# A change to a kernel

A Trainium2 kernel in raw Bass. Each change is traced through the code before it is run; then its result is given, and at the end why.

## The inputs

The reference program's inputs, by name, type and shape:

~~~text
x: float32 [4, 512, 256]
cond_1024: float32 [4, 256]
L0_cond_adaln_mamba_w: float32 [256, 768]
L0_cond_adaln_mamba_b: float32 [768]
L0_cond_adaln_mlp_w: float32 [256, 768]
L0_cond_adaln_mlp_b: float32 [768]
L0_cond_mlp_w1: float32 [256, 512]
L0_cond_mlp_w2: float32 [256, 512]
L0_cond_mlp_w3: float32 [512, 256]
L0_cond_fwd_in_w: float32 [256, 1024]
L0_cond_fwd_xproj_w: float32 [512, 640]
L0_cond_fwd_dt_bias: float32 [512]
L0_cond_fwd_A_log: float32 [512, 64]
L0_cond_fwd_D: float32 [512]
L0_cond_fwd_out_w: float32 [512, 256]
L0_cond_bwd_in_w: float32 [256, 1024]
L0_cond_bwd_xproj_w: float32 [512, 640]
L0_cond_bwd_dt_bias: float32 [512]
L0_cond_bwd_A_log: float32 [512, 64]
L0_cond_bwd_D: float32 [512]
L0_cond_bwd_out_w: float32 [512, 256]
L1_cond_mat_qkv_w: float32 [768, 256]
L1_cond_q_bias: float32 [256]
L1_cond_v_bias: float32 [256]
L1_cond_scale_mul: float32 [1, 16, 1, 1]
L1_cond_proj_w: float32 [256, 256]
L1_cond_proj_b: float32 [256]
L1_cond_ada_w: float32 [1536, 256]
L1_cond_ada_b: float32 [1536]
L1_cond_fc1_w: float32 [1024, 256]
L1_cond_fc1_b: float32 [1024]
L1_cond_fc2_w: float32 [256, 1024]
L1_cond_fc2_b: float32 [256]
~~~

## The kernel

This version passes the check below. Parts that the changes do not touch are left out, as marked.

~~~python
from contextlib import ExitStack
import concourse.bass as bass
from concourse import mybir
F32 = mybir.dt.float32
BF16 = mybir.dt.bfloat16
ALU = mybir.AluOpType
ACT = mybir.ActivationFunctionType
AX = mybir.AxisListType
P = 128
B = 4
L = 512
D = 256
DI = 512
NS = 64
HID = 512
FF = 1024
H = 16
HD = D // H
TT = L // P
KD = D // P
KI = DI // P
KH = HID // P
KF = FF // P
LANE = 32
HG = P // LANE
NG = H // HG
VW = HD + 1
RING = 4
CREDIT = RING + 1
EPS_MAMBA = 1e-5
EPS_LN = 1e-6
EPS_NORM = 1e-12
MAX_SCALE_MUL = 4.605170185988092
SHIFT, SCALE = 0, 1
GATE_MAMBA, GATE_MLP, GAMMA1, GAMMA2 = range(4)
Q_BIAS, V_BIAS, PROJ_B, FC2_B = range(4)
INPUTS = {
# ... lines 38 to 59 left out
def build(nc, inp, out):
    ctx = ExitStack()
    with ctx:
        def sb(name, shape, dtype=F32):
            return ctx.enter_context(nc.sbuf_tensor(name, shape, dtype))
        def sem(name):
            return ctx.enter_context(nc.semaphore(name))
        ident = sb("ident", [P, P])
        ident_bf = sb("ident_bf", [P, P], BF16)
        cond = sb("cond", [P, KD, B])
        silu_cond = sb("silu_cond", [P, KD, B])
        mod_b = sb("mod_b", [P, 4, 2, KD])
        mod = sb("mod", [P, 4, 2, KD, B])
        gate = sb("gate", [P, B, 4, D])
        in_w0 = sb("in_w0", [P, KD, 2 * DI])
# ... lines 75 to 84 left out
        a_neg = sb("a_neg", [P, 2, KI, NS])
# ... lines 86 to 108 left out
        h_t = sb("h_t", [P, KD, L])
        xs = sb("xs", [P, KI, L])
        silu_z = sb("silu_z", [P, KI, L])
        dt = sb("dt", [P, KI, L])
        dtx = sb("dtx", [P, KI, L])
        bc_rest = sb("bc_rest", [P, L])
        bc_parts = sb("bc_parts", [P, 3, L], BF16)
        y_gated = sb("y_gated", [P, 2, KI, L])
        scan_in = sb("scan_in", [P, 2 * RING, L])
        decay = scan_in[:, 0:RING, :]
        inflow = scan_in[:, RING:2 * RING, :]
        state = sb("state", [P, RING, L])
        c_rows = sb("c_rows", [P, 2, L])
# ... lines 122 to 129 left out
        v_ones = sb("v_ones", [P, TT, H, VW])
        qk_pad = scan_in[:, :, :].rearrange("p r l -> p (r l)").rearrange("p (t g c) -> p t g c", t=TT, g=2 * NG)
        norm_sq = sb("norm_sq", [P, TT, 2 * H])
        norm = sb("norm", [P, TT, 2 * H])
        norm_max = sb("norm_max", [P, TT, 2 * H])
        norm_inv = sb("norm_inv", [P, TT, 2 * H])
        q_t = dt[:, :, :]
        k_t = dtx[:, :, :]
        row_max = sb("row_max", [P, 2, TT])
        neg_max = sb("neg_max", [P, 2, TT])
        probs = y_gated[:, 0, :, :]
        probs_t = y_gated[:, 1, :, :]
        sum_inv = sb("sum_inv", [P, 2, TT])
        o_rows = state[:, 0:2, :].rearrange("p r l -> p (r l)").rearrange("p (t d) -> p t d", d=D)
        o_t = state[:, 2:2 + KD, :]
        biased = dt[:, 0:2, :].rearrange("p r l -> p (r l)").rearrange("p (t d) -> p t d", d=D)
        silu_a = log_part[:, :, :]
        ab = xs[:, :, :]
        gelu_h = y_gated[:, :, :, :].rearrange("p a k l -> p (a k) l")
        banks = [ctx.enter_context(nc.psum_tensor(f"bank{i}", [P, 512], F32)) for i in range(8)]
        first_loaded = sem("first_loaded")
        ssm_loaded = sem("ssm_loaded")
# ... lines 152 to 160 left out
        ident_ready = sem("ident_ready")
        ones_ready = sem("ones_ready")
        pads_ready = sem("pads_ready")
        diag_ready = sem("diag_ready")
# ... lines 165 to 186 left out
        dt_abs = sem("dt_abs")
        dt_exp = sem("dt_exp")
        dt_log = sem("dt_log")
        dt_ready = sem("dt_ready")
        dtx_ready = sem("dtx_ready")
        bc_ready = sem("bc_ready")
        bc_spread = sem("bc_spread")
        c_copied = sem("c_copied")
        decay_ready = sem("decay_ready")
        inflow_ready = sem("inflow_ready")
        scanned = sem("scanned")
        read_out = sem("read_out")
        summed = sem("summed")
# ... lines 200 to 221 left out
        neg_ready = sem("neg_ready")
        probs_ready = sem("probs_ready")
        probs_turned = sem("probs_turned")
        probs_t_even = sem("probs_t_even")
        probs_t_odd = sem("probs_t_odd")
        pv_mm = sem("pv_mm")
        sum_inv_ready = sem("sum_inv_ready")
        o_ready = sem("o_ready")
# ... lines 230 to 233 left out
        FIRST = ["cond", "mod_w", "mod_b", "gate_w", "gate_b"]
        SSM = ["in_w1", "xproj_w1", "dt_b", "a_log", "d_skip", "out_w"]
        REST = ["w3", "qkv_w", "row_b", "scale_mul", "proj_w", "fc1_b", "fc2_w"]
# ... lines 237 to 239 left out
        ROWS = ("gate_b", "row_b", "scale_mul")
        def load(eng, name, signal):
            if name[-1] in "01":
                src = inp[name[:-1]][int(name[-1])]
            else:
                src = inp[name].partition_broadcast(P) if name in ROWS else inp[name]
            if name == "scale_mul":
                src = inp[name][0, :].partition_broadcast(P)
            eng.dma_start(home[name], src).then_inc(signal, 16)
        RES = 4
# ... lines 250 to 254 left out
        def _(sp):
            sp.sem_inc(out_stored, 16)
            for name in FIRST:
                load(sp, name, first_loaded)
            sp.dma_start(x_in[:], x_rows[0]).then_inc(x_loaded, 16)
            load(sp, "in_w0", in0_loaded)
            load(sp, "xproj_w0", xproj0_loaded)
            for name in SSM:
                load(sp, name, ssm_loaded)
            for name in REST:
                load(sp, name, rest_loaded)
            def turns(b, last):
                sp.wait_ge(xproj_mm, b * 2 * (KI + 1) + KI + 1)
                load(sp, "w12", w12_loaded)
                sp.dma_start(fc1_w[:], inp["fc1_w"]).then_inc(fc1_loaded, 16)
                if not last:
                    sp.wait_ge(res_ready, (b * RES + 1) * 2)
                    sp.dma_start(x_in[:], x_rows[b + 1]).then_inc(x_loaded, 16)
                    sp.wait_ge(mlp_mm, (b + 1) * 2 * KH)
                    load(sp, "xproj_w0", xproj0_loaded)
                    sp.wait_ge(fc1_mm, (b + 1) * KF)
                    load(sp, "in_w0", in0_loaded)
                sp.wait_ge(res_ready, (b * RES + RES) * 2)
                sp.dma_start(out_rows[b], x_out[:]).then_inc(out_stored, 16)
            with sp.Fori(0, B - 1) as b:
                turns(b, False)
            turns(B - 1, True)
            sp.wait_ge(out_stored, 16 * (B + 1))
        @block.gpsimd
        def _(pool):
            pool.memset(ident[:], 0.0).then_inc(ident_zero, 1)
            pool.memset(v_ones[:], 1.0).then_inc(ones_ready, 1)
            pool.wait_ge(ident_zero, 1)
            pool.affine_select(out=ident[:], in_=ident[:], compare_op=ALU.not_equal, fill=1.0, base=0,
                               pattern=[[-1, P]], channel_multiplier=1).then_inc(ident_ready, 1)
            pool.wait_ge(ident_ready, 1)
            pool.tensor_copy(ident_bf[:], ident[:]).then_inc(ident_ready, 1)
            pool.wait_ge(ssm_loaded, 16 * len(SSM))
            for d in range(2):
                for k in range(KI):
                    pool.tensor_scalar(d_diag[:, d, k, :], ident[:], d_skip[:, d, k:k + 1], None,
                                       ALU.mult).then_inc(diag_ready, 1)
            pool.sem_inc(read_out, CREDIT)
            with pool.Fori(0, B) as b:
                for d in range(2):
                    n = b * 2 + d
                    for k in range(KI):
                        pool.wait_ge(dt_ready, n * KI + k + 1)
                        pool.tensor_tensor(dtx[:, k, :], dt[:, k, :], xs[:, k, :], ALU.mult).then_inc(dtx_ready, 1)
                    pool.wait_ge(dtx_ready, (n + 1) * KI)
                    pool.sem_inc(wait_over, 1)
                    with pool.Fori(0, NS // 2) as i:
                        for j in range(2):
                            row = n * NS + i * 2 + j
                            pool.wait_ge(c_copied, row + 1 + 2)
                            for k in range(KI):
                                pool.wait_ge(scanned, row * KI + k + 1 + CREDIT)
                                pool.wait_ge(summed, (n + row) * KI + k + 1)
                                pool.tensor_tensor(readout[:, k, :], state[:, k, :], c_rows[:, j, :],
                                                   ALU.mult).then_inc(read_out, 1)
                pool.wait_ge(y_ready, (b + 1) * 2 * KI)
                pool.sem_inc(wait_over, 1)
                pool.memset(qk_pad[:], 0.0).then_inc(pads_ready, 1)
                for t in range(TT):
                    pool.wait_ge(qk_ready, b * TT + t + 1)
                    pool.tensor_tensor(qk_sq[:, t, :], qk[:, t, :], qk[:, t, :], ALU.mult).then_inc(sq_ready, 1)
        @block.scalar
        def _(act):
            act.wait_ge(first_loaded, 16 * len(FIRST))
            act.activation(silu_cond[:], cond[:], ACT.Silu).then_inc(cond_ready, 1)
            act.wait_ge(ssm_loaded, 16 * len(SSM))
            act.activation(a_exp[:], a_log[:], ACT.Exp).then_inc(a_exp_done, 1)
            act.wait_ge(cap_ready, 1)
            act.activation(q_scale[:], scale_cap[:], ACT.Exp).then_inc(q_scale_ready, 1)
            def ln(b, i):
                n = b * 4 + i
                act.wait_ge(ln_var, n + 1)
                act.activation(std[:], var_eps[:], ACT.Sqrt).then_inc(ln_std, 1)
                act.wait_ge(ln_turned, n + 1)
                act.activation(h_t[:, 1, :], banks[1][:], ACT.Identity, bias=mod[:, i, SHIFT, 1, bass.ds(b, 1)],
                               scale=mod[:, i, SCALE, 1, bass.ds(b, 1)]).then_inc(ln_ready, 1)
            act.sem_inc(c_copied, 2)
            act.wait_ge(mod_ready, 2)
            act.wait_ge(gate_ready, 4 * B)
            act.wait_ge(a_ready, 1)
            a_pairs = a_neg[:].rearrange("p d k (i j) -> p d k i j", j=2)
            with act.Fori(0, B) as b:
                ln(b, 0)
                for d in range(2):
                    n = b * 2 + d
                    for m in range(2 * KI):
                        act.wait_ge(in_mm, n * 2 * KI + m + 1)
                        to = xs[:, m, :] if m < KI else silu_z[:, m - KI, :]
                        act.activation(to, banks[m][:], ACT.Silu).then_inc(in_ready, 1)
                    for k in range(KI):
                        act.wait_ge(dt_relu, n * KI + k + 1)
                        act.activation(log_part[:, k, :], banks[k][:], ACT.Abs,
                                       bias=dt_b[:, d, k:k + 1]).then_inc(dt_abs, 1)
                    act.wait_ge(dt_abs, (n + 1) * KI)
                    act.activation(log_part[:], log_part[:], ACT.Exp, scale=-1.0).then_inc(dt_exp, 1)
                    act.wait_ge(dt_exp, n + 1)
                    act.activation(log_part[:], log_part[:], ACT.Ln, bias=1.0).then_inc(dt_log, 1)
                    act.wait_ge(dt_ready, (n + 1) * KI)
                    with act.Fori(0, NS // 2) as i:
                        for j in range(2):
                            row = n * NS + i * 2 + j
                            act.wait_ge(bc_spread, row + 1)
                            act.wait_ge(read_out, (row - 1) * KI + CREDIT)
                            act.activation(c_rows[:, j, :], banks[2 + j][:], ACT.Copy).then_inc(c_copied, 1)
                            for k in range(KI):
                                act.wait_ge(scanned, row * KI + k + 1 + CREDIT - RING)
                                act.activation(decay[:, k, :], dt[:, k, :], ACT.Exp,
                                               scale=a_pairs[:, d, k, i, j:j + 1]).then_inc(decay_ready, 1)
                ln(b, 1)
                for m in range(KH):
                    act.wait_ge(mlp_mm, (b * KH + m) * 2 + 1)
                    act.activation(silu_a[:, m, :], banks[m][:], ACT.Silu).then_inc(mlp_silu, 1)
                ln(b, 2)
                act.wait_ge(norm_sq_ready, b + 1)
                act.activation(norm[:], norm_sq[:], ACT.Sqrt).then_inc(norm_ready, 1)
                for i in range(0, 2 * NG, 2):
                    act.wait_ge(qk_turned, b * 2 * NG + i + 1)
                    to = q_t[:, i, :] if i < NG else k_t[:, i - NG, :]
                    act.activation(to, banks[i][:], ACT.Copy).then_inc(qk_t_ready, 1)
                for h in range(H):
                    n = b * H + h
                    act.wait_ge(neg_ready, n + 1)
                    for t in range(TT):
                        act.activation(probs[:, t, :], banks[t][:], ACT.Exp,
                                       bias=neg_max[:, h % 2, t:t + 1]).then_inc(probs_ready, 1)
                    for kt in range(0, TT, 2):
                        act.wait_ge(probs_turned, n * TT + kt + 1)
                        act.activation(probs_t[:, kt, :], banks[4 + kt % 3][:], ACT.Copy).then_inc(probs_t_even, 1)
                act.wait_ge(o_turned, b + 1)
                act.activation(o_t[:, 1, :], banks[1][:], ACT.Copy).then_inc(o_t_ready, 1)
                ln(b, 3)
                for m in range(KF):
                    act.wait_ge(fc1_mm, b * KF + m + 1)
                    act.activation(gelu_h[:, m, :], banks[m][:], ACT.Gelu, bias=fc1_b[:, m:m + 1]).then_inc(fc1_ready, 1)
        @block.tensor
        def _(pe):
            pe.wait_ge(ident_ready, 2)
            pe.wait_ge(first_loaded, 16 * len(FIRST))
            pe.wait_ge(cond_ready, 1)
            for i in range(4):
                c = cond if i < 2 else silu_cond
                for w in range(2):
                    for f in range(KD):
# ... lines 403 to 420 left out
            pe.wait_ge(diag_ready, 2 * KI)
            def ln(b, i):
                n = b * 4 + i
                for t in range(TT):
                    pe.wait_ge(ln_norm, n * TT + t + 1)
                    for f in range(KD):
                        last = pe.transpose(banks[f][:, t * P:(t + 1) * P], x_norm[:, t, f * P:(f + 1) * P], ident[:])
                last.then_inc(ln_turned, 1)
                pe.wait_ge(ln_ready, (n + 1) * KD)
            ident_pairs = ident_bf[:].rearrange("p (i j) -> p i j", j=2)
            def spread(n, i, j):
                row = n * NS + i * 2 + j
                pe.wait_ge(inflow_ready, (row - 1) * KI + CREDIT)
                pe.wait_ge(c_copied, row + 1)
                for to, half in ((j, 0), (2 + j, NS // 2)):
                    for part in range(3):
                        last = pe.matmul(banks[to][:], ident_pairs[:, i + half, j:j + 1].to_broadcast([P, P]),
                                         bc_parts[:, part, :], start=(part == 0), stop=(part == 2))
                last.then_inc(bc_spread, 1)
            def sums(n, s):
                row = n * NS + s
                for k in range(KI):
                    pe.wait_ge(read_out, row * KI + k + 1 + CREDIT)
                    pe.matmul(banks[4 + k][:], ident[:], readout[:, k, :], start=False, stop=True,
                              skip_group_check=True).then_inc(summed, 1)
            def residual_rows(lhs, rhs, steps):
                for t in range(TT):
                    for c in range(steps):
                        last = pe.matmul(banks[t // 2][:, (t % 2) * D:(t % 2 + 1) * D], lhs(c, t), rhs(c),
                                         start=(c == 0), stop=(c == steps - 1))
                    if t % 2:
                        last.then_inc(res_mm, 1)
            with pe.Fori(0, B) as b:
                ln(b, 0)
                for d in range(2):
# ... lines 456 to 466 left out
                    pe.wait_ge(in_ready, (n + 1) * 2 * KI)
                    for m in range(KI + 1):
                        for kc in range(KI):
                            last = pe.matmul(banks[m][:], xproj_w[d][:, kc, m * P:(m + 1) * P], xs[:, kc, :],
                                             start=(kc == 0), stop=(kc == KI - 1))
                        last.then_inc(xproj_mm, 1)
                    pe.wait_ge(bc_ready, (n + 1) * 5)
                    pe.wait_ge(dt_abs, (n + 1) * KI)
                    pe.wait_ge(dt_relu, (n + 1) * KI)
                    for k in range(KI):
                        pe.matmul(banks[4 + k][:], d_diag[:, d, k, :], xs[:, k, :], start=True,
                                  stop=True).then_inc(summed, 1)
                    spread(n, 0, 0)
                    with pe.Fori(0, NS // 2 - 1) as i:
                        spread(n, i, 1)
                        sums(n, i * 2)
                        spread(n, i + 1, 0)
                        sums(n, i * 2 + 1)
                    spread(n, NS // 2 - 1, 1)
                    sums(n, NS - 2)
                    sums(n, NS - 1)
                pe.wait_ge(y_ready, (b + 1) * 2 * KI)
                residual_rows(lambda c, t: y_gated[:, c // KI, c % KI, t * P:(t + 1) * P],
                              lambda c: out_w[:, c // KI, c % KI, :], 2 * KI)
                ln(b, 1)
                pe.wait_ge(rest_loaded, 16 * len(REST))
                pe.wait_ge(w12_loaded, 16 * (b + 1))
# ... lines 494 to 511 left out
                for i in range(2 * NG):
                    for t in range(TT):
                        pe.wait_ge(qk_unit, b * TT + t + 1)
                        last = pe.transpose(banks[i][:, t * P:(t + 1) * P], qk_pad[:, t, i, :], ident[:])
                    last.then_inc(qk_turned, 1)
                pe.wait_ge(qk_t_ready, (b + 1) * 2 * NG)
                def scores(h):
                    a, g = (h % HG) * LANE, h // HG
                    if h:
                        pe.wait_ge(probs_ready, (b * H + h) * TT)
                    for t in range(TT):
                        last = pe.matmul(banks[t][:], q_t[a:a + HD, g, t * P:(t + 1) * P], k_t[a:a + HD, g, :],
                                         start=True, stop=True)
                    last.then_inc(scores_mm, 1)
                def turn(h):
                    pe.wait_ge(probs_ready, (b * H + h + 1) * TT)
                    for kt in range(TT):
                        if kt == 3:
                            pe.wait_ge(probs_t_even, (b * H + h) * 2 + 1)
                        for t in range(TT):
                            last = pe.transpose(banks[4 + kt % 3][:, t * P:(t + 1) * P],
                                                probs[:, t, kt * P:(kt + 1) * P], ident[:])
                        last.then_inc(probs_turned, 1)
                def weigh(h):
                    n = b * H + h
                    at = (h % 2) * TT * VW
                    pe.wait_ge(probs_t_even, (n + 1) * 2)
                    pe.wait_ge(probs_t_odd, (n + 1) * 2)
                    if h:
                        pe.wait_ge(o_ready, n)
                    for t in range(TT):
                        for kt in range(TT):
                            last = pe.matmul(banks[7][:, at + t * VW:at + (t + 1) * VW],
                                             probs_t[:, kt, t * P:(t + 1) * P], v_ones[:, kt, h, :],
                                             start=(kt == 0), stop=(kt == TT - 1))
                    last.then_inc(pv_mm, 1)
                scores(0)
                for h in range(H):
                    turn(h)
                    if h + 1 < H:
                        scores(h + 1)
                    weigh(h)
                pe.wait_ge(o_ready, (b + 1) * H)
                for t in range(TT):
                    for f in range(KD):
                        last = pe.transpose(banks[f][:, t * P:(t + 1) * P], o_rows[:, t, f * P:(f + 1) * P], ident[:])
                last.then_inc(o_turned, 1)
                pe.wait_ge(o_t_ready, (b + 1) * KD)
                residual_rows(lambda c, t: o_t[:, c, t * P:(t + 1) * P], lambda c: proj_w[:, c, :], KD)
# ... lines 561 to 570 left out
        def _(dve):
# ... lines 572 to 578 left out
            one_plus = mod[:, :, SCALE, :, :].rearrange("p i f b -> p i (f b)")
            dve.tensor_scalar(one_plus, one_plus, 1.0, None, ALU.add).then_inc(mod_ready, 2)
            for b in range(B):
                for g in range(4):
# ... lines 583 to 586 left out
            dve.wait_ge(a_exp_done, 1)
            dve.tensor_scalar(a_neg[:], a_exp[:], -1.0, None, ALU.mult).then_inc(a_ready, 1)
            dve.wait_ge(rest_loaded, 16 * len(REST))
            dve.tensor_scalar(scale_cap[:], scale_mul[:], MAX_SCALE_MUL, None, ALU.min).then_inc(cap_ready, 1)
            dve.wait_ge(gate_ready, 4 * B)
            dve.wait_ge(mod_ready, 2)
# ... lines 593 to 595 left out
            dve.sem_inc(scanned, CREDIT)
            def ln(b, i, x, eps):
                n = b * 4 + i
                if i:
                    dve.wait_ge(res_ready, (b * RES + i) * 2)
                for t in range(TT):
                    dve.bn_stats(stats[:, t, :], x[:, t, :]).then_inc(ln_stat, 1)
                dve.wait_ge(ln_stat, (n + 1) * TT)
                dve.sem_inc(wait_over, 1)
                for t in range(TT):
                    dve.bn_aggr(mean_var[:, t, :], stats[:, t, :]).then_inc(ln_aggr, 1)
                dve.wait_ge(ln_aggr, (n + 1) * TT)
                dve.tensor_scalar(var_eps[:], mean_var[:, :, 1], eps, None, ALU.add).then_inc(ln_var, 1)
                dve.wait_ge(ln_std, n + 1)
                dve.reciprocal(rstd[:], std[:]).then_inc(ln_rstd, 1)
                dve.wait_ge(ln_rstd, n + 1)
                for t in range(TT):
                    dve.tensor_scalar(x_norm[:, t, :], x[:, t, :], mean_var[:, t, 0:1], rstd[:, t:t + 1],
                                      ALU.subtract, ALU.mult).then_inc(ln_norm, 1)
                dve.wait_ge(ln_turned, n + 1)
                dve.tensor_scalar(h_t[:, 0, :], banks[0][:], mod[:, i, SCALE, 0, bass.ds(b, 1)], mod[:, i, SHIFT, 0, bass.ds(b, 1)],
                                  ALU.mult, ALU.add).then_inc(ln_ready, 1)
            def residual(b, i, g, bias=None):
                for p in range(2):
                    n = (b * RES + i) * 2 + p
                    tiles = slice(2 * p, 2 * p + 2)
                    dve.wait_ge(res_mm, n + 1)
                    src = banks[p][:].rearrange("p (t d) -> p t d", d=D)
                    if bias is not None:
                        dve.tensor_tensor(biased[:, tiles, :], src, row_b[:, bias:bias + 1, :].to_broadcast([P, 2, D]),
                                          ALU.add).then_inc(res_biased, 1)
                        dve.wait_ge(res_biased, b * 4 + (2 if i == 3 else 0) + p + 1)
                        src = biased[:, tiles, :]
                    dve.tensor_tensor(gated[:, tiles, :], src, gate[:, b, g, :].unsqueeze(1).to_broadcast([P, 2, D]),
                                      ALU.mult).then_inc(res_gated, 1)
                    dve.wait_ge(res_gated, n + 1)
                    dve.tensor_tensor(x_of[i + 1][:, tiles, :], x_of[i][:, tiles, :], gated[:, tiles, :],
                                      ALU.add).then_inc(res_ready, 1)
            with dve.Fori(0, B) as b:
                dve.wait_ge(x_loaded, (b + 1) * 16)
                ln(b, 0, x_in, EPS_MAMBA)
                for d in range(2):
# ... lines 638 to 646 left out
                    dve.wait_ge(bc_ready, n * 5 + 2)
                    dve.tensor_copy(bc_parts[:, 1, :], bc_rest[:]).then_inc(bc_ready, 1)
                    dve.wait_ge(bc_ready, n * 5 + 3)
                    dve.tensor_tensor(bc_rest[:], bc_rest[:], bc_parts[:, 1, :], ALU.subtract).then_inc(bc_ready, 1)
                    dve.wait_ge(bc_ready, n * 5 + 4)
                    dve.tensor_copy(bc_parts[:, 2, :], bc_rest[:]).then_inc(bc_ready, 1)
                    dve.wait_ge(dt_log, n + 1)
                    dve.wait_ge(dt_relu, (n + 1) * KI)
# ... lines 655 to 658 left out
                    time = slice(None, None, -1) if d else slice(None)
                    def inflow_of(row, j, k):
                        dve.tensor_tensor(inflow[:, k, :], dtx[:, k, :], banks[j][:], ALU.mult).then_inc(inflow_ready, 1)
                    def scan(row, k):
                        unit = row * KI + k
                        dve.wait_ge(decay_ready, unit + 1)
                        dve.wait_ge(inflow_ready, unit + 1 + CREDIT)
                        dve.wait_ge(read_out, unit + 1 + CREDIT - RING)
                        dve.tensor_tensor_scan(state[:, k, time], decay[:, k, time], inflow[:, k, time], 0.0,
                                               ALU.mult, ALU.add).then_inc(scanned, 1)
                    with dve.Fori(0, NS // 2) as i:
                        for j in range(2):
# ... lines 671 to 678 left out
                    for k in range(KI):
                        dve.wait_ge(summed, ((n + 1) * (NS + 1) - 1) * KI + k + 1)
                        dve.tensor_tensor(y_gated[:, d, k, :], banks[4 + k][:], silu_z[:, k, :],
                                          ALU.mult).then_inc(y_ready, 1)
                residual(b, 0, GATE_MAMBA)
                ln(b, 1, x_ssm, EPS_MAMBA)
                dve.wait_ge(out_stored, 16 * (b + 1))
                for m in range(KH):
                    dve.wait_ge(mlp_silu, b * KH + m + 1)
                    dve.wait_ge(mlp_mm, (b * KH + m + 1) * 2)
                    dve.tensor_tensor(ab[:, m, :], banks[4 + m][:], silu_a[:, m, :], ALU.mult).then_inc(mlp_ready, 1)
                residual(b, 1, GATE_MLP)
                ln(b, 2, x_mlp, EPS_LN)
# ... lines 692 to 701 left out
                dve.wait_ge(norm_ready, b + 1)
                dve.tensor_scalar(norm_max[:], norm[:], EPS_NORM, None, ALU.max).then_inc(norm_max_ready, 1)
                dve.wait_ge(norm_max_ready, b + 1)
                dve.reciprocal(norm_inv[:], norm_max[:]).then_inc(norm_inv_ready, 1)
                dve.wait_ge(norm_inv_ready, b + 1)
                dve.tensor_tensor(norm_inv[:, :, 0:H], norm_inv[:, :, 0:H],
                                  q_scale[:].unsqueeze(1).to_broadcast([P, TT, H]), ALU.mult).then_inc(q_inv_ready, 1)
                dve.wait_ge(q_inv_ready, b + 1)
                dve.wait_ge(pads_ready, b + 1)
                for t in range(TT):
                    pad = qk_pad[:, t, :, :].rearrange("p g (h e) -> p (g h) e", e=LANE)
                    dve.tensor_tensor(pad[:, :, 0:HD], qk[:, t, :].rearrange("p (h e) -> p h e", e=HD),
                                      norm_inv[:, t, :].unsqueeze(2).to_broadcast([P, 2 * H, HD]),
                                      ALU.mult).then_inc(qk_unit, 1)
                for i in range(1, 2 * NG, 2):
                    dve.wait_ge(qk_turned, b * 2 * NG + i + 1)
                    to = q_t[:, i, :] if i < NG else k_t[:, i - NG, :]
                    dve.tensor_copy(to, banks[i][:]).then_inc(qk_t_ready, 1)
                def maxima(h):
                    n = b * H + h
                    dve.wait_ge(scores_mm, n + 1)
                    for t in range(TT):
                        last = dve.tensor_reduce(row_max[:, h % 2, t:t + 1], banks[t][:], AX.X, ALU.max)
                    last.then_inc(max_ready, 1)
                    dve.wait_ge(max_ready, n + 1)
                    dve.tensor_scalar(neg_max[:, h % 2, :], row_max[:, h % 2, :], -1.0, None, ALU.mult).then_inc(neg_ready, 1)
                def divide(h):
                    n = b * H + h
                    o = banks[7][:, (h % 2) * TT * VW:(h % 2 + 1) * TT * VW].rearrange("p (t e) -> p t e", e=VW)
                    dve.wait_ge(pv_mm, n + 1)
                    dve.reciprocal(sum_inv[:, h % 2, :], o[:, :, HD]).then_inc(sum_inv_ready, 1)
                    dve.wait_ge(sum_inv_ready, n + 1)
                    dve.tensor_tensor(o_rows[:, :, h * HD:(h + 1) * HD], o[:, :, 0:HD],
                                      sum_inv[:, h % 2, :].unsqueeze(2).to_broadcast([P, TT, HD]),
                                      ALU.mult).then_inc(o_ready, 1)
                maxima(0)
                for h in range(H):
                    for kt in range(1, TT, 2):
                        dve.wait_ge(probs_turned, (b * H + h) * TT + kt + 1)
                        dve.tensor_copy(probs_t[:, kt, :], banks[4 + kt % 3][:]).then_inc(probs_t_odd, 1)
                    if h + 1 < H:
                        maxima(h + 1)
                    divide(h)
                dve.wait_ge(o_turned, b + 1)
                dve.tensor_copy(o_t[:, 0, :], banks[0][:]).then_inc(o_t_ready, 1)
                residual(b, 2, GAMMA1, PROJ_B)
                ln(b, 3, x_att, EPS_LN)
                residual(b, 3, GAMMA2, FC2_B)
def kernel(**inputs):
# ... lines 751 to 753 left out
    a = {k: np.asarray(v) for k, v in inputs.items()}
    def cut(w):
        return w.reshape(-1, P, *w.shape[1:]).swapaxes(0, 1)
    mamba_w, mlp_w, ada_w = a["L0_cond_adaln_mamba_w"], a["L0_cond_adaln_mlp_w"], a["L1_cond_ada_w"].T
    mamba_b, mlp_b, ada_b = a["L0_cond_adaln_mamba_b"], a["L0_cond_adaln_mlp_b"], a["L1_cond_ada_b"]
    def col(w, i):
        return w[..., i * D:(i + 1) * D]
    pairs_w = [(col(mamba_w, 0), col(mamba_w, 1)), (col(mlp_w, 0), col(mlp_w, 1)),
# ... lines 762 to 765 left out
    gates_b = [col(mamba_b, 2), col(mlp_b, 2), col(ada_b, 0), col(ada_b, 1)]
    def both(name):
        return np.stack([cut(a[f"L0_cond_{d}_{name}"]) for d in ("fwd", "bwd")], 1)
    laid = {
# ... lines 770 to 793 left out
    for name, shape in INPUTS.items():
        arrays[f"in_{name}"] = np.ascontiguousarray(laid[name]).reshape(shape)
        aps[name] = nc.dram_tensor(f"in_{name}", shape, F32, kind="ExternalInput").ap()
    out = nc.dram_tensor("out", [B, L, D], F32, kind="ExternalOutput").ap()
# ... lines 798 to 801 left out
~~~

## The check

Each version is built for the chip and then run in the instruction-level simulator with its race detector on. The run must end, and the outputs must be finite and agree with the reference within bounds. A version can fail by a data race, a semaphore race, a deadlock, NaN or inf, wrong values, a read of memory that it has not written, or a refusal by the build. The simulator fills memory that was never written with NaN and refuses most reads of bytes that still belong to an earlier tile. The race detector takes semaphore waits and drains, with what follows from them, as order. Queue order serves between TensorE's matmuls and transposes, except in the row-tile case below; on another engine it does not order a compute instruction's write after an earlier compute instruction's read, whatever the distance. It also counts as data races, when nothing orders them, two engines on one PSUM bank and 32-partition quadrant, reads included; two matmuls from different row tiles of one tiling mode into one bank and quadrant; and two Pool instructions in which different Q7 cores both read or both write the same 16 partitions, the cores being counted from each operand's start partition. A wait on an engine's compute instruction covers its earlier compute instructions. Most reads of SBUF or PSUM bytes last written under another tensor's name are refused, padding included.

## Change 1, to the kernel above

~~~diff
--- before.py
+++ after.py
@@ -24,7 +24,10 @@
 LANE = 32
 HG = P // LANE
 NG = H // HG
+STEPS = TT * NG
 VW = HD + 1
+PARTS = 3
+QUAD = 32
 RING = 4
 CREDIT = RING + 1
 EPS_MAMBA = 1e-5
@@ -65,7 +68,7 @@
         def sem(name):
             return ctx.enter_context(nc.semaphore(name))
         ident = sb("ident", [P, P])
-        ident_bf = sb("ident_bf", [P, P], BF16)
+        row_pick = sb("row_pick", [PARTS * QUAD, QUAD], BF16)
         cond = sb("cond", [P, KD, B])
         silu_cond = sb("silu_cond", [P, KD, B])
         mod_b = sb("mod_b", [P, 4, 2, KD])
@@ -112,7 +115,8 @@
         dt = sb("dt", [P, KI, L])
         dtx = sb("dtx", [P, KI, L])
         bc_rest = sb("bc_rest", [P, L])
-        bc_parts = sb("bc_parts", [P, 3, L], BF16)
+        bc_parts = sb("bc_parts", [P, PARTS, L], BF16)
+        bc_stack = sb("bc_stack", [PARTS * QUAD, P // QUAD, L], BF16)
         y_gated = sb("y_gated", [P, 2, KI, L])
         scan_in = sb("scan_in", [P, 2 * RING, L])
         decay = scan_in[:, 0:RING, :]
@@ -135,11 +139,11 @@
         norm_inv = sb("norm_inv", [P, TT, 2 * H])
         q_t = dt[:, :, :]
         k_t = dtx[:, :, :]
-        row_max = sb("row_max", [P, 2, TT])
-        neg_max = sb("neg_max", [P, 2, TT])
+        row_max = sb("row_max", [P, 2, HG])
+        neg_max = sb("neg_max", [P, 2, HG])
         probs = y_gated[:, 0, :, :]
         probs_t = y_gated[:, 1, :, :]
-        sum_inv = sb("sum_inv", [P, 2, TT])
+        sum_inv = sb("sum_inv", [P, 2, HG])
         o_rows = state[:, 0:2, :].rearrange("p r l -> p (r l)").rearrange("p (t d) -> p t d", d=D)
         o_t = state[:, 2:2 + KD, :]
         biased = dt[:, 0:2, :].rearrange("p r l -> p (r l)").rearrange("p (t d) -> p t d", d=D)
@@ -190,6 +194,7 @@
         dt_ready = sem("dt_ready")
         dtx_ready = sem("dtx_ready")
         bc_ready = sem("bc_ready")
+        bc_stacked = sem("bc_stacked")
         bc_spread = sem("bc_spread")
         c_copied = sem("c_copied")
         decay_ready = sem("decay_ready")
@@ -263,10 +268,18 @@
                 load(sp, name, ssm_loaded)
             for name in REST:
                 load(sp, name, rest_loaded)
+            def stack(n):
+                sp.wait_ge(bc_ready, (n + 1) * 5)
+                for q in range(P // QUAD):
+                    for part in range(PARTS):
+                        sp.dma_start(bc_stack[part * QUAD:(part + 1) * QUAD, q, :],
+                                     bc_parts[q * QUAD:(q + 1) * QUAD, part, :]).then_inc(bc_stacked, 16)
             def turns(b, last):
+                stack(b * 2)
                 sp.wait_ge(xproj_mm, b * 2 * (KI + 1) + KI + 1)
                 load(sp, "w12", w12_loaded)
                 sp.dma_start(fc1_w[:], inp["fc1_w"]).then_inc(fc1_loaded, 16)
+                stack(b * 2 + 1)
                 if not last:
                     sp.wait_ge(res_ready, (b * RES + 1) * 2)
                     sp.dma_start(x_in[:], x_rows[b + 1]).then_inc(x_loaded, 16)
@@ -288,7 +301,10 @@
             pool.affine_select(out=ident[:], in_=ident[:], compare_op=ALU.not_equal, fill=1.0, base=0,
                                pattern=[[-1, P]], channel_multiplier=1).then_inc(ident_ready, 1)
             pool.wait_ge(ident_ready, 1)
-            pool.tensor_copy(ident_bf[:], ident[:]).then_inc(ident_ready, 1)
+            for q in range(PARTS):
+                rows = slice(q * QUAD, (q + 1) * QUAD)
+                pool.tensor_copy(row_pick[rows, :], ident[rows, rows]).then_inc(ident_ready, 1)
+                pool.wait_ge(ident_ready, 2 + q)
             pool.wait_ge(ssm_loaded, 16 * len(SSM))
             for d in range(2):
                 for k in range(KI):
@@ -337,7 +353,7 @@
             act.wait_ge(mod_ready, 2)
             act.wait_ge(gate_ready, 4 * B)
             act.wait_ge(a_ready, 1)
-            a_pairs = a_neg[:].rearrange("p d k (i j) -> p d k i j", j=2)
+            a_pairs = a_neg[:].rearrange("p d k (j i) -> p d k j i", j=2)
             with act.Fori(0, B) as b:
                 ln(b, 0)
                 for d in range(2):
@@ -364,7 +380,7 @@
                             for k in range(KI):
                                 act.wait_ge(scanned, row * KI + k + 1 + CREDIT - RING)
                                 act.activation(decay[:, k, :], dt[:, k, :], ACT.Exp,
-                                               scale=a_pairs[:, d, k, i, j:j + 1]).then_inc(decay_ready, 1)
+                                               scale=a_pairs[:, d, k, j, bass.ds(i, 1)]).then_inc(decay_ready, 1)
                 ln(b, 1)
                 for m in range(KH):
                     act.wait_ge(mlp_mm, (b * KH + m) * 2 + 1)
@@ -376,15 +392,15 @@
                     act.wait_ge(qk_turned, b * 2 * NG + i + 1)
                     to = q_t[:, i, :] if i < NG else k_t[:, i - NG, :]
                     act.activation(to, banks[i][:], ACT.Copy).then_inc(qk_t_ready, 1)
-                for h in range(H):
-                    n = b * H + h
+                for u in range(STEPS):
+                    n = b * STEPS + u
                     act.wait_ge(neg_ready, n + 1)
-                    for t in range(TT):
-                        act.activation(probs[:, t, :], banks[t][:], ACT.Exp,
-                                       bias=neg_max[:, h % 2, t:t + 1]).then_inc(probs_ready, 1)
-                    for kt in range(0, TT, 2):
-                        act.wait_ge(probs_turned, n * TT + kt + 1)
-                        act.activation(probs_t[:, kt, :], banks[4 + kt % 3][:], ACT.Copy).then_inc(probs_t_even, 1)
+                    for i in range(HG):
+                        act.activation(probs[:, i, :], banks[i][:], ACT.Exp,
+                                       bias=neg_max[:, u % 2, i:i + 1]).then_inc(probs_ready, 1)
+                    for i in range(0, HG, 2):
+                        act.wait_ge(probs_turned, n * HG + i + 1)
+                        act.activation(probs_t[:, i, :], banks[4 + i % 3][:], ACT.Copy).then_inc(probs_t_even, 1)
                 act.wait_ge(o_turned, b + 1)
                 act.activation(o_t[:, 1, :], banks[1][:], ACT.Copy).then_inc(o_t_ready, 1)
                 ln(b, 3)
@@ -393,7 +409,7 @@
                     act.activation(gelu_h[:, m, :], banks[m][:], ACT.Gelu, bias=fc1_b[:, m:m + 1]).then_inc(fc1_ready, 1)
         @block.tensor
         def _(pe):
-            pe.wait_ge(ident_ready, 2)
+            pe.wait_ge(ident_ready, 1 + PARTS)
             pe.wait_ge(first_loaded, 16 * len(FIRST))
             pe.wait_ge(cond_ready, 1)
             for i in range(4):
@@ -427,19 +443,17 @@
                         last = pe.transpose(banks[f][:, t * P:(t + 1) * P], x_norm[:, t, f * P:(f + 1) * P], ident[:])
                 last.then_inc(ln_turned, 1)
                 pe.wait_ge(ln_ready, (n + 1) * KD)
-            ident_pairs = ident_bf[:].rearrange("p (i j) -> p i j", j=2)
             def spread(n, i, j):
                 row = n * NS + i * 2 + j
                 pe.wait_ge(inflow_ready, (row - 1) * KI + CREDIT)
                 pe.wait_ge(c_copied, row + 1)
-                for to, half in ((j, 0), (2 + j, NS // 2)):
-                    for part in range(3):
-                        last = pe.matmul(banks[to][:], ident_pairs[:, i + half, j:j + 1].to_broadcast([P, P]),
-                                         bc_parts[:, part, :], start=(part == 0), stop=(part == 2))
+                pick = row_pick[:, bass.ds(i, 1)].to_broadcast([PARTS * QUAD, P])
+                for c in range(2):
+                    last = pe.matmul(banks[2 * c + j][:], pick, bc_stack[:, c * NS // QUAD + j, :], start=True, stop=True)
                 last.then_inc(bc_spread, 1)
-            def sums(n, s):
+            def sums(n, s, channels):
                 row = n * NS + s
-                for k in range(KI):
+                for k in channels:
                     pe.wait_ge(read_out, row * KI + k + 1 + CREDIT)
                     pe.matmul(banks[4 + k][:], ident[:], readout[:, k, :], start=False, stop=True,
                               skip_group_check=True).then_inc(summed, 1)
@@ -470,21 +484,21 @@
                             last = pe.matmul(banks[m][:], xproj_w[d][:, kc, m * P:(m + 1) * P], xs[:, kc, :],
                                              start=(kc == 0), stop=(kc == KI - 1))
                         last.then_inc(xproj_mm, 1)
-                    pe.wait_ge(bc_ready, (n + 1) * 5)
+                    pe.wait_ge(bc_stacked, (n + 1) * 16 * PARTS * P // QUAD)
                     pe.wait_ge(dt_abs, (n + 1) * KI)
                     pe.wait_ge(dt_relu, (n + 1) * KI)
                     for k in range(KI):
                         pe.matmul(banks[4 + k][:], d_diag[:, d, k, :], xs[:, k, :], start=True,
                                   stop=True).then_inc(summed, 1)
                     spread(n, 0, 0)
+                    spread(n, 0, 1)
                     with pe.Fori(0, NS // 2 - 1) as i:
-                        spread(n, i, 1)
-                        sums(n, i * 2)
-                        spread(n, i + 1, 0)
-                        sums(n, i * 2 + 1)
-                    spread(n, NS // 2 - 1, 1)
-                    sums(n, NS - 2)
-                    sums(n, NS - 1)
+                        for j in range(2):
+                            sums(n, i * 2 + j, range(KI - 1))
+                            spread(n, i + 1, j)
+                            sums(n, i * 2 + j, range(KI - 1, KI))
+                    for j in range(2):
+                        sums(n, NS - 2 + j, range(KI))
                 pe.wait_ge(y_ready, (b + 1) * 2 * KI)
                 residual_rows(lambda c, t: y_gated[:, c // KI, c % KI, t * P:(t + 1) * P],
                               lambda c: out_w[:, c // KI, c % KI, :], 2 * KI)
@@ -515,43 +529,43 @@
                         last = pe.transpose(banks[i][:, t * P:(t + 1) * P], qk_pad[:, t, i, :], ident[:])
                     last.then_inc(qk_turned, 1)
                 pe.wait_ge(qk_t_ready, (b + 1) * 2 * NG)
-                def scores(h):
-                    a, g = (h % HG) * LANE, h // HG
-                    if h:
-                        pe.wait_ge(probs_ready, (b * H + h) * TT)
-                    for t in range(TT):
-                        last = pe.matmul(banks[t][:], q_t[a:a + HD, g, t * P:(t + 1) * P], k_t[a:a + HD, g, :],
-                                         start=True, stop=True)
+                def scores(t, g):
+                    n = b * STEPS + t * NG + g
+                    if t or g:
+                        pe.wait_ge(probs_ready, n * HG)
+                    for i in range(HG):
+                        a = slice(i * LANE, i * LANE + HD)
+                        last = pe.matmul(banks[i][:], q_t[a, g, t * P:(t + 1) * P], k_t[a, g, :], start=True, stop=True)
                     last.then_inc(scores_mm, 1)
-                def turn(h):
-                    pe.wait_ge(probs_ready, (b * H + h + 1) * TT)
-                    for kt in range(TT):
-                        if kt == 3:
-                            pe.wait_ge(probs_t_even, (b * H + h) * 2 + 1)
-                        for t in range(TT):
-                            last = pe.transpose(banks[4 + kt % 3][:, t * P:(t + 1) * P],
-                                                probs[:, t, kt * P:(kt + 1) * P], ident[:])
+                def turn(t, g):
+                    n = b * STEPS + t * NG + g
+                    for i in range(HG):
+                        pe.wait_ge(probs_ready, n * HG + i + 1)
+                        if i == 3:
+                            pe.wait_ge(probs_t_even, n * 2 + 1)
+                        for kt in range(TT):
+                            last = pe.transpose(banks[4 + i % 3][:, kt * P:(kt + 1) * P],
+                                                probs[:, i, kt * P:(kt + 1) * P], ident[:])
                         last.then_inc(probs_turned, 1)
-                def weigh(h):
-                    n = b * H + h
-                    at = (h % 2) * TT * VW
+                def weigh(t, g):
+                    n = b * STEPS + t * NG + g
                     pe.wait_ge(probs_t_even, (n + 1) * 2)
                     pe.wait_ge(probs_t_odd, (n + 1) * 2)
-                    if h:
+                    if t or g:
                         pe.wait_ge(o_ready, n)
-                    for t in range(TT):
+                    for i in range(HG):
                         for kt in range(TT):
-                            last = pe.matmul(banks[7][:, at + t * VW:at + (t + 1) * VW],
-                                             probs_t[:, kt, t * P:(t + 1) * P], v_ones[:, kt, h, :],
-                                             start=(kt == 0), stop=(kt == TT - 1))
+                            last = pe.matmul(banks[7][:, i * VW:(i + 1) * VW], probs_t[:, i, kt * P:(kt + 1) * P],
+                                             v_ones[:, kt, g * HG + i, :], start=(kt == 0), stop=(kt == TT - 1))
                     last.then_inc(pv_mm, 1)
-                scores(0)
-                for h in range(H):
-                    turn(h)
-                    if h + 1 < H:
-                        scores(h + 1)
-                    weigh(h)
-                pe.wait_ge(o_ready, (b + 1) * H)
+                steps = [(t, g) for t in range(TT) for g in range(NG)]
+                scores(*steps[0])
+                for u, step in enumerate(steps):
+                    turn(*step)
+                    if step != steps[-1]:
+                        scores(*steps[u + 1])
+                    weigh(*step)
+                pe.wait_ge(o_ready, (b + 1) * STEPS)
                 for t in range(TT):
                     for f in range(KD):
                         last = pe.transpose(banks[f][:, t * P:(t + 1) * P], o_rows[:, t, f * P:(f + 1) * P], ident[:])
@@ -717,31 +731,32 @@
                     dve.wait_ge(qk_turned, b * 2 * NG + i + 1)
                     to = q_t[:, i, :] if i < NG else k_t[:, i - NG, :]
                     dve.tensor_copy(to, banks[i][:]).then_inc(qk_t_ready, 1)
-                def maxima(h):
-                    n = b * H + h
+                def maxima(u):
+                    n = b * STEPS + u
                     dve.wait_ge(scores_mm, n + 1)
-                    for t in range(TT):
-                        last = dve.tensor_reduce(row_max[:, h % 2, t:t + 1], banks[t][:], AX.X, ALU.max)
+                    for i in range(HG):
+                        last = dve.tensor_reduce(row_max[:, u % 2, i:i + 1], banks[i][:], AX.X, ALU.max)
                     last.then_inc(max_ready, 1)
                     dve.wait_ge(max_ready, n + 1)
-                    dve.tensor_scalar(neg_max[:, h % 2, :], row_max[:, h % 2, :], -1.0, None, ALU.mult).then_inc(neg_ready, 1)
-                def divide(h):
-                    n = b * H + h
-                    o = banks[7][:, (h % 2) * TT * VW:(h % 2 + 1) * TT * VW].rearrange("p (t e) -> p t e", e=VW)
+                    dve.tensor_scalar(neg_max[:, u % 2, :], row_max[:, u % 2, :], -1.0, None, ALU.mult).then_inc(neg_ready, 1)
+                def divide(u):
+                    n = b * STEPS + u
+                    t, g = u // NG, u % NG
+                    o = banks[7][:, 0:HG * VW].rearrange("p (i e) -> p i e", e=VW)
                     dve.wait_ge(pv_mm, n + 1)
-                    dve.reciprocal(sum_inv[:, h % 2, :], o[:, :, HD]).then_inc(sum_inv_ready, 1)
+                    dve.reciprocal(sum_inv[:, u % 2, :], o[:, :, HD]).then_inc(sum_inv_ready, 1)
                     dve.wait_ge(sum_inv_ready, n + 1)
-                    dve.tensor_tensor(o_rows[:, :, h * HD:(h + 1) * HD], o[:, :, 0:HD],
-                                      sum_inv[:, h % 2, :].unsqueeze(2).to_broadcast([P, TT, HD]),
+                    dve.tensor_tensor(o_rows[:, t, g * HG * HD:(g + 1) * HG * HD].rearrange("p (i e) -> p i e", e=HD),
+                                      o[:, :, 0:HD], sum_inv[:, u % 2, :].unsqueeze(2).to_broadcast([P, HG, HD]),
                                       ALU.mult).then_inc(o_ready, 1)
                 maxima(0)
-                for h in range(H):
-                    for kt in range(1, TT, 2):
-                        dve.wait_ge(probs_turned, (b * H + h) * TT + kt + 1)
-                        dve.tensor_copy(probs_t[:, kt, :], banks[4 + kt % 3][:]).then_inc(probs_t_odd, 1)
-                    if h + 1 < H:
-                        maxima(h + 1)
-                    divide(h)
+                for u in range(STEPS):
+                    for i in range(1, HG, 2):
+                        dve.wait_ge(probs_turned, (b * STEPS + u) * HG + i + 1)
+                        dve.tensor_copy(probs_t[:, i, :], banks[4 + i % 3][:]).then_inc(probs_t_odd, 1)
+                    if u + 1 < STEPS:
+                        maxima(u + 1)
+                    divide(u)
                 dve.wait_ge(o_turned, b + 1)
                 dve.tensor_copy(o_t[:, 0, :], banks[0][:]).then_inc(o_t_ready, 1)
                 residual(b, 2, GAMMA1, PROJ_B)
~~~

### Trace

1. Hunks in order.
 - Constants `STEPS = TT * NG` = 16, `PARTS = 3`, `QUAD = 32`.
 - `ident_bf` goes; `row_pick` [96, 32] BF16 comes.
 - `bc_stack` [96, 4, 512] BF16 is new, 4096 bytes a partition.
 - `row_max`, `neg_max`, `sum_inv` are sized by HG = 4, as TT was.
 - New semaphore `bc_stacked`; SP gains `stack(n)`, 12 DMAs, called twice in `turns`.
 - Pool makes `row_pick` in three copies.
 - ACT: `a_pairs` is cut "(j i)"; attention goes by step u.
 - PE: `ident_ready` wait 4; new `spread`, `sums(channels)`, `bc_stacked` wait, row loop, attention by (t, g).
 - DVE: maxima, copies and divide by u.

2. `row_pick`. After `affine_select`, ident_ready = 1. Copy q writes rows 32q..32q+31 from `ident[rows, rows]`, a 32x32 identity block, at start partitions 0, 32, 64. Values go 2, 3, 4, each followed by `pool.wait_ge(ident_ready, 2 + q)`. Do different Q7 cores clash? Copy q=1 has its first two cores read partitions 32..63, which other cores handled in `affine_select` and handle again in the `d_diag` ops. The wait for 1 precedes the copies, and the wait for 4 precedes `d_diag`. PE waits `1 + PARTS` = 4. All 96x32 elements are written by then.

3. `stack(n)`. SP waits `bc_ready >= (n+1)*5`; the fifth increment is on `bc_parts[:, 2, :]`, so all three parts are done. DMA (q, part) moves partitions 32q.. of one part to partitions 32*part.. of slot q. That is 32 partitions on both sides, BF16 to BF16, with no cast and partitions in dim 0. The 12 DMAs give 192. PE waits `(n + 1) * 16 * PARTS * P // QUAD` = (n+1)*6144//32: 192 for n=0, 768 for n=3, 1536 for n=7. Every DMA of that direction must then have landed in full, the full-count rule that the Trainium skill's page on DMA gives. The floor division acts on a loop expression; its support by the builder is not visible in the printed lines.

4. Can DMAs of n+1 fill the count early or overwrite `bc_stack` under a reader? They need bc_ready of n+1, which follows xproj of n+1, since the split reads that result; the first lines of the split are left out. PE issues that xproj after its wait on 192*(n+1) and after the last `spread` of n, and a wait on a PE instruction covers its earlier ones. The same chain protects `bc_parts`: DVE overwrites it only after PE has seen the DMAs that read it complete.

5. Removed wait: `pe.wait_ge(bc_ready, (n + 1) * 5)` also guarded bank 4, the xproj output of m=4, before `d_diag` writes `banks[4 + k]`. The new wait carries that through SP: bc_ready, then DMA, then bc_stacked. So the removal leaves no gap.

6. SP hang? For b=0 all loads are issued first, then `stack(0)`, w12, fc1_w, `stack(1)`. Direction 1 uses `in_w1` and `xproj_w1`, already issued in SSM. `x_in` of the next batch is issued after res_ready of residual 0, which comes after both stacks. Batch b+1's `stack` is reached after `out_rows[b]`, whose wait is on batch b only. In the last batch the stacks run outside the `if`. No cycle appears.

7. `spread` arithmetic. `pick` is column i, giving ones at partitions i, 32+i, 64+i, K=96, M=128. The moving operand is `bc_stack[:, 2c + j, :]`, so the sum of three parts is row 64c + 32j + i. B goes to bank j, C to bank 2+j, as the readers `banks[j]` and `banks[2 + j]` expect. State is 32j+i, and `a_pairs[:, d, k, j, ds(i, 1)]` picks index 32j+i. Step 0, i=0, j=1: state 32 in both. Middle, i=15, j=0: 15. Last, i=31, j=1: 63. The order of states does not affect the sum over them. The BF16 start offset of i elements is a multiple of 2 bytes, and 96 matching partitions start at 0.

8. PE row order: spreads 0 and 1, then for row r: sums k=0..2, spread r+2, sum k=3; the tail sums 62 and 63. bc_spread rises by row. Does spread r+2 overwrite a bank in use? It waits `inflow_ready (r+1)*4 + CREDIT`, so inflows through row r are done, and `c_copied r+3`, two of them initial, so copies 0..r are done. Row r has the same j, hence banks j and 2+j are free. For row 1 at the start, banks 1 and 3 hold dt data, closed by the `dt_abs` and `dt_relu` waits.

9. Could spread r+2 before sum (r, 3) hang? It needs inflow (r, 3). That ring slot is freed by scan (r-1, 3), which needs decay (r-1, 3) and readout (r-2, 3), in turn needing sum (r-3, 3). PE has passed all of those. The C copy of row r needs readouts through r-2. Part of DVE's loop is left out (lines 671 to 678), but inflow of r+1 needs spread r+1, already issued one row earlier. Compared with the old order, each spread comes no later. Last trip i=30, j=1: r=61 issues spread 63. No cycle.

10. Scores. Head g*4+i lies at partitions 32i..32i+15 of group g; `a = slice(i*32, i*32+16)`, into `banks[i]`. Four row tiles now run within one step: do two share a bank? Bank i receives only row tile i. The increment sits on i=3; the Trainium skill's TensorE page says matmuls complete in program order even across tiles, and the check lets a wait cover earlier instructions. Next step's writes wait `probs_ready n*4`.

11. Turn: i maps to banks 4, 5, 6, 4. The i=3 write waits `probs_t_even n*2+1`, ACT's copy of i=0. The next step's bank 4 follows `weigh`, which waits for DVE's i=3 copy. The finer wait `n*HG+i+1` guards exactly `probs[:, i, :]`. ACT then reads banks 0..3 while PE writes 4..6: distinct banks.

12. Weigh: `probs_t[:, i, kt*P:..]` is keys by queries, `v_ones[:, kt, g*4+i, :]` the matching key tile. Columns i*17..i*17+16, 68 in all. Groups run one after another, so clearing bits harms no open group. Bank 7 has one buffer; `o_ready n` requires the divides through u-1.

13. Divide: t = u//4, g = u%4 match `steps`; output [P, 4, 16] at columns 64g of row tile t. u=0 gives (0,0), u=7 gives (1,3), u=15 gives (3,3). For reuse of `sum_inv` slot u%2, pv_mm of u+2 follows o_ready of u. `neg_max` and `row_max` reuse go through probs_ready and scores_mm. The counts 2 evens, 2 odds, 4 turned and 4 probs per step all agree at n=63.

14. `probs_t` for u+1 is overwritten after probs_turned of u+1, which PE issues after `weigh(u)`. `probs` for u+1 follows scores(u+1), issued after `turn(u)`. Both are ordered.

15. Weighing: no fault was found. The riskiest new access is the PE read of `bc_stack`, filled by 12 DMAs; `pe.wait_ge(bc_stacked, ...)` closes it, with the xproj chain for reuse. What remains open is SBUF space for about 4 KiB more, not summable from the printed lines, and the division in a wait value. The forecast is a pass.

Verdict before the run: it passes the check (chance of passing: 83 in 100).

### Result

The version passed the check.

## Why change 1 passed

A near version failed with a data race:

~~~text
RaceCondition: Serialization hazard (Pool instruction with Q7 core 0 reading SBUF partitions 32-47 then Pool instruction with Q7 core 2 reading SBUF partitions 32-47): the earlier instruction is Pool instruction #10 and engine Pool is only synchronized with Pool instructions through #8 when the current instruction issues; two Q7 cores both reading, or both writing, the same 16 SBUF partitions at the same time can corrupt data and hang the Pool engine (seen on trn2 hardware). Make the Pool engine wait for the earlier instruction's completion before it issues the current one.
Earlier instruction:
[cut]
~~~

From that version to this one:

~~~diff
--- before.py
+++ after.py
@@ -305,4 +305,5 @@
                 rows = slice(q * QUAD, (q + 1) * QUAD)
                 pool.tensor_copy(row_pick[rows, :], ident[rows, rows]).then_inc(ident_ready, 1)
+                pool.wait_ge(ident_ready, 2 + q)
             pool.wait_ge(ssm_loaded, 16 * len(SSM))
             for d in range(2):
~~~

The fragile place is Pool's fill of `row_pick`. The copy with q = 1 starts at partition 32, so core 0 handles 32-47 and core 1 handles 48-63. The `d_diag` ops that follow read `ident[:]` from partition 0, where core 2 handles 32-47. The rule comes from the message: two Q7 cores that both read, or both write, the same 16 partitions need a completion wait between the two Pool instructions. The Trainium skill's GPSIMD page supports it in part, since it says consecutive Pool instructions are no barrier between the cores.

The added `pool.wait_ge(ident_ready, 2 + q)` gives waits for 2, 3 and 4, and the last precedes every `d_diag` op.

The near version lacks that line. Its message has core 0 and then core 2 reading 32-47, with #10 as the earlier instruction and synchronization only through #8. #10 is likely the q = 1 copy, #8 `affine_select`, and the later one the first `d_diag` op. `wait_ge(ssm_loaded, ...)` counts DMAs, so it orders no Pool copy.

Before the change, `pool.tensor_copy(ident_bf[:], ident[:])` started at partition 0, like the `d_diag` ops, so each partition kept its core. The hazard is real on trn2; this version on a chip is not run.

The trace in hindsight. Step 2 decided it: it asked which cores handle partitions 32..63 in `affine_select`, the q = 1 copy and `d_diag`, and closed it with "the wait for 4 precedes `d_diag`". The near run confirms that this wait is needed. Step 15 named `bc_stack` as riskiest, though the near version broke at `row_pick`. The counts hold: 12 DMAs of 16 make 192 per direction, 1536 for n = 7, and spread 63 goes out at i = 30, j = 1. The pass settles the doubts on SBUF space and on the floor division inside a wait. Steps 4 and 9 rested partly on left-out lines, the start of the split and part of DVE's row loop, and said so.

To carry over. When a full-height Pool instruction is replaced by pieces that start at other partitions, count the Q7 cores from each operand's start partition and check for a completion wait before the next Pool instruction that reads or writes those partitions from another start.
